# A change to a kernel

A Trainium2 kernel in raw Bass. Each change is traced through the code before it is run; then its result is given, and at the end why.

## The inputs

The reference program's inputs, by name, type and shape:

~~~text
L0_attn_x: float32 [4, 256, 256]
L0_attn_q_kernel: float32 [16, 256, 128]
L0_attn_kv_kernel: float32 [2, 8, 256, 128]
L0_attn_out_kernel: float32 [16, 128, 256]
L0_attn_q_norm_scale: float32 [128]
L0_attn_k_norm_scale: float32 [128]
L0_ffn_w_gate: float32 [256, 1024]
L0_ffn_w_up: float32 [256, 1024]
L0_ffn_w_down: float32 [1024, 256]
L1_attn_W_K: float32 [16, 128, 256]
L1_attn_W_Q: float32 [16, 128, 256]
L1_attn_W_V: float32 [16, 128, 256]
L1_attn_W_O: float32 [256, 2048]
L1_ffn_W1: float32 [1024, 256]
L1_ffn_W2: float32 [256, 1024]
L1_ffn_W3: float32 [1024, 256]
~~~

## The kernel

This version passes the check below. Parts that the changes do not touch are left out, as marked.

~~~python
from contextlib import ExitStack
import concourse.bass as bass
from concourse import mybir
F32 = mybir.dt.float32
F32R = mybir.dt.float32r
U8, U16 = mybir.dt.uint8, mybir.dt.uint16
ALU = mybir.AluOpType
ACT = mybir.ActivationFunctionType
AX_X = mybir.AxisListType.X
P = 128
D = 256
NC = D // P
TOK = 1024
TILES = TOK // P
DH = 128
PAIRS = 8
UNITS = 8 * PAIRS
HID = 1024
LN_EPS = 1e-5
RMS_EPS = 1e-6
ATTN_SCALE = 0.08838834764831845
ROPE_BASE = 10000.0
HIGH = 3.0e38
MASKED = -1.0e30
WA = (1024, 1536)
WA_FFN = 2048
WB = 512
WB_FFN = 1024
FIRST_SLOT, LOOP_FROM, LOOP_STEP, LOOPS, LAST_SLOT = -5, 11, 16, 3, 70
FIRST_TAIL = UNITS - 8 + 7
TAIL_SLOT = UNITS - 4
SECOND_OUTPUT_FROM, SECOND_OUTPUT_TQ = UNITS - 10, UNITS - 6
HI_HI, HI_LO, LO_HI = (0, 0), (0, 1), (1, 0)
PASSES = (HI_HI, HI_LO, LO_HI)
def live(it, c):
    return it is not None or 0 <= c < UNITS
def need(eng, sem, it, c, per=1):
    if it is not None:
        eng.wait_ge(sem, it * (LOOP_STEP * per) + max(c, 1))
    elif c > 0:
        eng.wait_ge(sem, c)
def need_pairs(eng, sem, it, c, per_pair):
    if it is not None:
        eng.wait_ge(sem, it * (2 * per_pair) + c)
    elif c > 0:
        eng.wait_ge(sem, c)
def build(nc, x_in, wa, wax, wb, wdown0, w2t, consts, scales, out):
    with ExitStack() as ctx:
        def sb(name, shape, dt=F32):
            return ctx.enter_context(nc.sbuf_tensor(name, shape, dt))
        def sem(name):
            return ctx.enter_context(nc.semaphore(name))
        bank = [ctx.enter_context(nc.psum_tensor(f"bank{i}", [P, 512], F32)) for i in range(8)]
        S_BANK, PJ_BANK, TQ_BANK, PT_BANK, O_BANK, OP_BANK = 0, 2, 4, 5, 6, 7
        x = sb("x", [P, TILES, D])
        xT = [sb("xT_hi", [P, NC, TOK], F32R), sb("xT_lo", [P, NC, TOK], F32R)]
        xn = sb("xn", [P, 4, D])
        raw_a = sb("raw_a", [P, 2, 1536])
        raw_b = sb("raw_b", [P, 2, WB_FFN])
        a_w = [[sb(f"a_{part}{s}", [P, WA_FFN], F32R) for part in ("hi", "lo")] for s in range(2)]
        b_w = [[sb(f"b_{part}{s}", [P, WB_FFN], F32R) for part in ("hi", "lo")] for s in range(2)]
        qk = sb("qk", [P, 4, TOK])
        v = sb("v", [P, 2, TILES, 2 * DH])
        enc = [sb("enc_hi", [P, 2, TOK], F32R), sb("enc_lo", [P, 2, TOK], F32R)]
        scores = sb("scores", [P, 2, 384])
        probs = sb("probs", [P, 4, 384])
        probs_t = sb("probs_t", [P, 2, 384])
        negmax = sb("negmax", [P, 2, 2])
        rowsum = sb("rowsum", [P, 4, 2])
        rinv = sb("rinv", [P, 4, 2])
        sumsq = sb("sumsq", [P, 2, 3])
        meansq = sb("meansq", [P, 2, 3])
        rms_r = sb("rms_r", [P, TILES, 3])
        rot_a = sb("rot_a", [P, 2, 384])
        rot_b = sb("rot_b", [P, 2, 384])
        cos_t = sb("cos_t", [P, 2, 3, DH])
        sin_t = sb("sin_t", [P, 2, 3, DH])
        cst = sb("cst", [P, 1536])
        scl = sb("scl", [P, 4, DH])
        ident = cst[:, 0:128]
        mask = [cst[:, 768:1152], cst[:, 1152:1536]]
        cos_c = cst[:, 256:512].rearrange("p (i d) -> p i d", i=2)
        sin_c = cst[:, 512:768].rearrange("p (i d) -> p i d", i=2)
        had = cst[:, 128:256]
        zero = sb("zero", [P, 1])
        neg_half = sb("neg_half", [P, TILES])
        ln_stats = sb("ln_stats", [P, 4, 6])
        ln_mv = sb("ln_mv", [P, TILES, 2])
        ln_ve = sb("ln_ve", [P, TILES])
        ln_r = sb("ln_r", [P, TILES])
        gate = sb("gate", [P, 2, 512])
        squares = gate[:, 0, 0:384]
        hid = qk[:, :, :].rearrange("p (b h) t -> p b (h t)", b=2).rearrange("p b (j t) -> p b j t", j=4)
        mag = v[:, 0, :, :].rearrange("p t d -> p (t d)").rearrange("p (j t) -> p j t", j=4)
        hid_late = [v[:, 1, :, :].rearrange("p t d -> p (t d)").rearrange("p (j t) -> p j t", j=4),
                    sb("hid_last", [P, 4, 512])]
        hid_last = hid_late[1]
        work = sb("work", [P, 2560])
        flags = work[:, 0:1024].bitcast(U8).rearrange("p (n t) -> p n t", t=512)
        sums = work[:, 1024:1536].bitcast(U8).rearrange("p (n t) -> p n t", t=512)
        votes = work[:, 1536:2048].bitcast(U8).rearrange("p (n t) -> p n t", t=512)
        flags2, sums2, votes2 = (a.bitcast(U16) for a in (flags, sums, votes))
        encf = [e[:, :, :].rearrange("p h t -> p (h t)").rearrange("p (j t) -> p j t", j=4) for e in enc]
        w2_a = sb("w2_a", [P, 8, D])
        w2_b = work[:, 0:8 * D].rearrange("p (a d) -> p a d", d=D)
        s_x = [sem(f"x_loaded{i}") for i in range(4)]
        s_ident, s_rope, s_mask = sem("identity_loaded"), sem("rotation_loaded"), sem("masks_loaded")
        s_scl, s_w2 = sem("scales_loaded"), sem("w2_loaded")
        s_zero, s_half, s_scq = (sem(n) for n in ("zero_set", "half_set", "qscale_made"))
        s_sin, s_cos, s_second = (sem(n) for n in ("sin_made", "cos_made", "second_head_tables"))
        ln = {n: sem("ln_" + n) for n in ("stats", "mv", "ve", "r", "xn", "turned", "hi", "lo")}
        names = ("scores", "max", "exp", "rinv", "pnorm", "pt", "ptev", "pv", "ehi", "elo", "op", "opadd",
                 "proj", "vproj", "qkev", "vev", "sq", "ss", "ms", "rp", "rot", "radd", "roped", "tq", "tqev",
                 "a0hi", "a0", "ahi", "a", "bhi", "b")
        at = [{n: sem(f"L{L}_{n}") for n in names} for L in range(2)]
        raw_as = [[sem(f"L{L}_raw_a{s}") for s in range(2)] for L in range(2)]
        raw_bs = [[sem(f"L{L}_raw_b{s}") for s in range(2)] for L in range(2)]
        fnames = ("whi", "w", "gate", "up", "silu", "h", "abs", "cmp", "hs", "hi", "lo", "whi2", "w2", "down", "xadd")
        ff = [{n: sem(f"F{f}_{n}") for n in fnames} for f in range(2)]
        s_late, s_late_hi, s_late_lo = (sem("late_columns_" + n) for n in ("loaded", "high", "low"))
        s_bf, s_hadmm, s_hadev = (sem(n) for n in ("butterfly", "had_product", "w2_made"))
        s_out = sem("stored")
        def ffn_pieces(f):
            rest, main = WA_FFN - WA[f], WA[f]
            late = [[(f"x{s}", s, main + c, c) for c in range(0, rest, 512)] for s in range(2)]
            first = [("a9", 1, c, c) for c in range(0, main, 512)]
            ps = first + late[1] if f == 0 else late[0] + late[1] + first
            if f == 1:
                ps += [(f"b{s}", s, c, c) for s in range(2) for c in (0, 512)]
            return ps
        pieces = [ffn_pieces(f) for f in range(2)]
        POOL_PIECES = 2
        def pieces_until(f, last):
            return max(i + 1 for i, p in enumerate(pieces[f]) if p[0] == last)
        def need_pieces(eng, f, last):
            n = pieces_until(f, last)
            if f == 0 and n > POOL_PIECES:
                eng.wait_ge(ff[0]["w2"], n - POOL_PIECES)
            else:
                eng.wait_ge(ff[f]["w"], n)
        def ln_dve_bn(dve, st, t):
            nc.vector.bn_stats(ln_stats[:, t % 4, :], x[:, t, :]).then_inc(ln["stats"], 1)
        def ln_dve_aggr(dve, st, t):
            dve.wait_ge(ln["stats"], 8 * st + t + 1)
            nc.vector.bn_aggr(ln_mv[:, t, :], ln_stats[:, t % 4, :]).then_inc(ln["mv"], 1)
        def ln_dve_ve(dve, st, t):
            dve.wait_ge(ln["mv"], 8 * st + t + 1)
            nc.vector.tensor_scalar(ln_ve[:, t:t + 1], ln_mv[:, t, 1:2], LN_EPS, None, ALU.add).then_inc(ln["ve"], 1)
        def ln_dve_stats(dve, st, *tiles):
            for step in (ln_dve_bn, ln_dve_aggr, ln_dve_ve):
                for t in tiles:
                    step(dve, st, t)
        def ln_dve_stats_two(dve, st, t):
            for step in (ln_dve_bn, ln_dve_aggr):
                for i in (t, t + 1):
                    step(dve, st, i)
            dve.wait_ge(ln["mv"], 8 * st + t + 2)
            nc.vector.tensor_scalar(ln_ve[:, t:t + 2].unsqueeze(2), ln_mv[:, t:t + 2, 1:2], LN_EPS, None,
                                    ALU.add).then_inc(ln["ve"], 2)
        def ln_pool_two(pool, st, t):
            pool.wait_ge(ln["ve"], 8 * st + t + 2)
            nc.gpsimd.tensor_tensor(ln_r[:, t:t + 2], ln_ve[:, t:t + 2], neg_half[:, 0:2], ALU.pow).then_inc(ln["r"], 2)
        def ln_pool(pool, st, t):
            i = 8 * st + t
            pool.wait_ge(ln["ve"], i + 1)
            nc.gpsimd.tensor_tensor(ln_r[:, t:t + 1], ln_ve[:, t:t + 1], neg_half[:, 0:1], ALU.pow).then_inc(ln["r"], 1)
        def ln_dve_scale(dve, st, t):
            i = 8 * st + t
            dve.wait_ge(ln["r"], i + 1)
            if i >= 4:
                dve.wait_ge(ln["turned"], i - 3)
            nc.vector.tensor_scalar(xn[:, t % 4, :], x[:, t, :], ln_mv[:, t, 0:1], ln_r[:, t:t + 1],
                                    ALU.subtract, ALU.mult).then_inc(ln["xn"], 1)
        def ln_pe(pe, st, t, bk):
            i = 8 * st + t
            pe.wait_ge(ln["xn"], i + 1)
            for c in range(NC):
                mm = pe.transpose(bank[bk][:, c * P:(c + 1) * P], xn[:, t % 4, c * P:(c + 1) * P], ident)
            mm.then_inc(ln["turned"], 1)
        def ln_act(act, st, t, bk):
            i = 8 * st + t
            act.wait_ge(ln["turned"], i + 1)
            src = bank[bk][:, 0:D].rearrange("p (c t) -> p c t", c=NC)
            nc.scalar.copy(xT[0][:, :, t * P:(t + 1) * P], src).then_inc(ln["hi"], 1)
        def ln_dve_lo(dve, st, t, bk):
            i = 8 * st + t
            dve.wait_ge(ln["hi"], i + 1)
            src = bank[bk][:, 0:D].rearrange("p (c t) -> p c t", c=NC)
            nc.vector.tensor_tensor(xT[1][:, :, t * P:(t + 1) * P], src, xT[0][:, :, t * P:(t + 1) * P].bitcast(F32),
                                    ALU.subtract).then_inc(ln["lo"], 1)
        def output_bank(m):
            if m < SECOND_OUTPUT_FROM or m % 2:
                return bank[OP_BANK]
            return bank[TQ_BANK if m >= SECOND_OUTPUT_TQ else PJ_BANK]
        def pe_scores(pe, L, it, c):
            s = at[L]
            if live(it, c):
                u = c % 8
                b, hh = u // 2, u % 2
                need(pe, s["max"], it, 2 * c - 2, 2)
                if L == 0:
                    need(pe, s["tqev"], it, c - hh + 2)
                    q, k = hh, 2
                else:
                    need(pe, s["qkev"], it, c - u + 4 * (b // 2) + 2 * hh + 2)
                    q, k = 2 * hh, 2 * hh + 1
                ps = bank[S_BANK + c % 2]
                t0 = b * D
                pe.matmul(ps[:, 0:128], qk[:, q, t0:t0 + 128], qk[:, k, t0:t0 + 128], start=True, stop=True)
                pe.matmul(ps[:, 128:384], qk[:, q, t0 + 128:t0 + 256], qk[:, k, t0:t0 + 256],
                          start=True, stop=True).then_inc(s["scores"], 1)
        def pe_output(pe, L, it, c):
            s = at[L]
            m = c - 6
            if live(it, m):
                t, slot = m % 8, (m // 8) % 2
                need(pe, s["elo"], it, m - t % 2 + 2)
                if t == 0:
                    need_pairs(pe, s["b"], it, 4 * (m // 8 + 1), 4)
                if m == SECOND_OUTPUT_FROM:
                    pe.wait_ge(s["rot" if L == 0 else "qkev"], UNITS - 1)
                elif m == SECOND_OUTPUT_TQ:
                    pe.wait_ge(s["tqev" if L == 0 else "vev"], UNITS)
                elif m > SECOND_OUTPUT_FROM:
                    pe.wait_ge(s["opadd"], m - 1)
                else:
                    need(pe, s["opadd"], it, m)
                for i, (h, (l, r)) in enumerate([(h, p) for h in range(2) for p in PASSES]):
                    mm = pe.matmul(output_bank(m)[:, 0:D], enc[l][:, h, t * P:(t + 1) * P],
                                   b_w[slot][r][:, h * D:(h + 1) * D], start=i == 0, stop=i == 5)
                mm.then_inc(s["op"], 1)
        def pe_turn_probs(pe, L, it, c):
            s = at[L]
            m = c - 2
            if live(it, m):
                need(pe, s["pnorm"], it, 2 * m + 2, 2)
                need(pe, s["ptev"], it, m)
                for j in range(3):
                    mm = pe.transpose(bank[PT_BANK][:, j * P:(j + 1) * P], probs[:, m % 4, j * P:(j + 1) * P], ident)
                mm.then_inc(s["pt"], 1)
        def pe_values(pe, L, it, c):
            s = at[L]
            m = c - 3
            if live(it, m):
                u = m % 8
                b, hh = u // 2, u % 2
                vc = 0 if L == 0 else hh * DH
                need(pe, s["ptev"], it, m + 1)
                need(pe, s["vev"], it, m - hh + 2)
                need(pe, s["elo"], it, m)
                pe.matmul(bank[O_BANK][:, 0:256], v[:, m // 8 % 2, 2 * b, vc:vc + DH], probs_t[:, m % 2, 0:256],
                          start=True, stop=False, skip_group_check=True)
                pe.matmul(bank[O_BANK][:, 128:256], v[:, m // 8 % 2, 2 * b + 1, vc:vc + DH], probs_t[:, m % 2, 256:384],
                          start=False, stop=True, skip_group_check=True).then_inc(s["pv"], 1)
        def pe_turn_heads(pe, L, it, c):
            s = at[L]
            if L == 0:
                m = c + 3
                if live(it, m):
                    need(pe, s["roped"], it, m + 1)
                    need(pe, s["tqev"], it, m)
                    for j in range(3):
                        mm = pe.transpose(bank[TQ_BANK][:, j * P:(j + 1) * P], rot_a[:, m % 2, j * P:(j + 1) * P], ident)
                    mm.then_inc(s["tq"], 1)
        def pe_slot(pe, L, it, c):
            s = at[L]
            if c >= TAIL_SLOT:
# ... lines 268 to 271 left out
                pe_turn_heads(pe, L, it, c)
                return
            if not (L == 1 and it is None and c < 2):
                pe_scores(pe, L, it, c)
            m = c + 5
            if live(it, m):
                t, slot = m % 8, (m // 8) % 2
                if t == 0:
                    if it is None and m == 0:
                        pe.wait_ge(s["a0"], 1 if L == 0 else 4)
                    else:
                        need_pairs(pe, s["a"], it, 4 * (m // 8), 4)
                if it is None and m < 8:
                    ready = m + 1 if L == 0 else 4 * (m // 4 + 1)
                    pe.wait_ge(ln["lo"], 16 * L + ready)
                ps = bank[PJ_BANK + m % 2]
                if L == 0:
                    need(pe, s["rot"], it, m - 1)
                    for i, (g, (l, r)) in enumerate([(g, p) for g in range(NC) for p in PASSES]):
                        mm = pe.matmul(ps[:, :], xT[l][:, g, t * P:(t + 1) * P], a_w[slot][r][:, g * 512:(g + 1) * 512],
                                       start=i == 0, stop=i == 5)
                else:
                    half, w = t // 4, t % 4
                    need(pe, s["qkev"], it, m - 1)
                    for i, (g, (l, r)) in enumerate([(g, p) for g in range(NC) for p in PASSES]):
                        mm = pe.matmul(ps[:, :], a_w[slot][l][:, g * 768 + w * P:g * 768 + (w + 1) * P],
                                       xT[r][:, g, half * 512:(half + 1) * 512], start=i == 0, stop=i == 5)
                mm.then_inc(s["proj"], 1)
            pe_output(pe, L, it, c)
            if L == 1:
                m = c + 5
                if live(it, m):
                    t, slot = m % 8, (m // 8) % 2
                    if it is None and m < 8:
                        pe.wait_ge(ln["lo"], 16 + 4 * (m // 4 + 1))
                    need(pe, s["vev"], it, m)
                    for i, (g, (l, r)) in enumerate([(g, p) for g in range(NC) for p in PASSES]):
                        mm = pe.matmul(bank[TQ_BANK][:, 0:D], xT[l][:, g, t * P:(t + 1) * P],
                                       a_w[slot][r][:, g * 768 + 512:(g + 1) * 768], start=i == 0, stop=i == 5)
                    mm.then_inc(s["vproj"], 1)
            pe_turn_probs(pe, L, it, c)
            pe_values(pe, L, it, c)
            pe_turn_heads(pe, L, it, c)
            if c == TAIL_SLOT - 1:
                pe_scores(pe, L, it, TAIL_SLOT)
        def act_turned(act, L, it, m):
            s = at[L]
            if live(it, m):
                need(act, s["pt"], it, m + 1)
                need(act, s["pv"], it, m - 1)
                nc.scalar.copy(probs_t[:, m % 2, :], bank[PT_BANK][:, 0:384]).then_inc(s["ptev"], 1)
        def act_slot(act, L, it, c):
            s = at[L]
            if c <= TAIL_SLOT:
                act_turned(act, L, it, c - 3)
            m = c - 4
            if live(it, m):
                u = m % 8
                b, hh = u // 2, u % 2
                need(act, s["pv"], it, m + 1)
                need(act, s["op"], it, m - hh - 6)
                nc.scalar.copy(enc[0][:, hh, b * D:(b + 1) * D], bank[O_BANK][:, 0:D]).then_inc(s["ehi"], 1)
            m = c + 4
            if live(it, m):
                t = m % 8
                need(act, s["proj"], it, m + 1)
                if L == 0:
                    need(act, s["ss"], it, m)
                    nc.scalar.activation(squares, bank[PJ_BANK + m % 2][:, 0:384], ACT.Square).then_inc(s["sq"], 1)
                    need(act, s["pv"], it, m - t % 2 - 14)
                    nc.scalar.copy(v[:, m // 8 % 2, t, 0:DH], bank[PJ_BANK + m % 2][:, 384:512]).then_inc(s["vev"], 1)
                else:
                    half, w = t // 4, t % 4
                    need(act, s["scores"], it, m - t + 4 * half - 4)
                    if it is None and m in (0, 2):
                        act.wait_ge(ff[0]["down"], 4 + 2 * m)
                    nc.scalar.copy(qk[:, w, half * 512:(half + 1) * 512], bank[PJ_BANK + m % 2][:, :]).then_inc(s["qkev"], 1)
                    if it is None and m == 3:
                        ln_act(act, 2, 6, LN2_BANK[6])
                        ln_act(act, 2, 7, LN2_BANK[7])
                    need(act, s["vproj"], it, m + 1)
                    need(act, s["pv"], it, m - t % 2 - 14)
                    if it is None and m == 0:
                        act.wait_ge(ff[0]["cmp"], 12)
                    elif it is None and m == 8:
                        act.wait_ge(ff[0]["down"], 12)
                    nc.scalar.copy(v[:, m // 8 % 2, t, :], bank[TQ_BANK][:, 0:D]).then_inc(s["vev"], 1)
            if L == 0:
                m = c + 2
                if live(it, m):
                    t = m % 8
                    need(act, s["tq"], it, m + 1)
                    need(act, s["scores"], it, m - t % 2 - 6)
                    nc.scalar.copy(qk[:, 0:3, t * P:(t + 1) * P],
                                   bank[TQ_BANK][:, 0:384].rearrange("p (a t) -> p a t", a=3)).then_inc(s["tqev"], 1)
            if c >= TAIL_SLOT:
                act_turned(act, L, it, c - 2)
            if live(it, c):
                need(act, s["pt"], it, c - 3)
                for r, (c0, c1) in enumerate(((0, 128), (128, 384))):
                    need(act, s["max"], it, 2 * c + 1 + r, 2)
                    nc.scalar.activation(probs[:, c % 4, c0:c1], scores[:, c % 2, c0:c1], ACT.Exp,
                                         bias=negmax[:, c % 2, r:r + 1], scale=-1.0,
                                         accum_out=rowsum[:, c % 4, r:r + 1]).then_inc(s["exp"], 1)
        def dve_normalise(dve, L, it, c):
            s, m = at[L], c - 1
            if live(it, m):
                need(dve, s["exp"], it, 2 * m + 2, 2)
                nc.vector.reciprocal(rinv[:, m % 4, :], rowsum[:, m % 4, :]).then_inc(s["rinv"], 1)
                need(dve, s["rinv"], it, m + 1)
                for r, (c0, c1) in enumerate(((0, 128), (128, 384))):
                    nc.vector.tensor_scalar(probs[:, m % 4, c0:c1], probs[:, m % 4, c0:c1], rinv[:, m % 4, r:r + 1], None,
                                            ALU.mult).then_inc(s["pnorm"], 1)
        def dve_residual(dve, L, it, c):
            s, m = at[L], c - 7
            if live(it, m):
                need(dve, s["op"], it, m + 1)
                nc.vector.tensor_tensor(x[:, m % 8, :], output_bank(m)[:, 0:D], x[:, m % 8, :], ALU.add).then_inc(s["opadd"], 1)
        def dve_enc_lo(dve, L, it, c):
            s, m = at[L], c - 4
            if live(it, m):
                w = m % 8
                need(dve, s["ehi"], it, m + 1)
                dst = slice((w // 2) * D, (w // 2 + 1) * D)
                nc.vector.tensor_tensor(enc[1][:, w % 2, dst], bank[O_BANK][:, 0:D], enc[0][:, w % 2, dst].bitcast(F32),
                                        ALU.subtract).then_inc(s["elo"], 1)
        def dve_scores_wait(dve, L, it, c):
            s = at[L]
            if live(it, c):
                need(dve, s["scores"], it, c + 1)
                need(dve, s["exp"], it, 2 * c - 2, 2)
                if L == 0:
                    need(dve, s["rp"], it, c - c % 2 + 2)
        def dve_maxima(dve, L, it, c):
            s = at[L]
            if live(it, c):
                b, hh = c % 8 // 2, c % 2
                for r, (c0, c1) in enumerate(((0, 128), (128, 384))):
                    scale = rms_r[:, 2 * b + r, hh:hh + 1] if L == 0 else -float(DH) ** -0.5
                    nc.vector.tensor_tensor_reduce(out=scores[:, c % 2, c0:c1], in0=bank[S_BANK + c % 2][:, c0:c1],
                                                   in1=mask[L][:, c0:c1], scale=scale, scalar=HIGH, op0=ALU.add, op1=ALU.min,
                                                   accum_out=negmax[:, c % 2, r:r + 1]).then_inc(s["max"], 1)
        def dve_slot(dve, L, it, c):
            s = at[L]
            if c < TAIL_SLOT:
                dve_normalise(dve, L, it, c)
                dve_residual(dve, L, it, c)
                dve_scores_wait(dve, L, it, c)
                dve_enc_lo(dve, L, it, c)
                dve_maxima(dve, L, it, c)
            else:
                if c < UNITS:
                    dve_residual(dve, L, it, c)
                    dve_enc_lo(dve, L, it, c)
                    dve_scores_wait(dve, L, it, c)
                    dve_maxima(dve, L, it, c)
                    dve_normalise(dve, L, it, c)
                return
            m = c + 4
            if live(it, m):
                t = m % 8
                if L == 0:
                    ps = bank[PJ_BANK + m % 2]
                    need(dve, s["sq"], it, m + 1)
                    nc.vector.reduce_sum(sumsq[:, m % 2, :], squares.rearrange("p (a d) -> p a d", a=3),
                                         AX_X).then_inc(s["ss"], 1)
                    need(dve, s["vev"], it, m + 1)
                    need(dve, s["tq"], it, m - 1)
                    nc.vector.tensor_tensor(rot_a[:, m % 2, :], ps[:, 0:384],
                                            cos_t[:, t % 2, :, :].rearrange("p a d -> p (a d)"), ALU.mult)
                    need(dve, s["ss"], it, m + 1)
                    need(dve, s["rp"], it, m - 1)
                    nc.vector.tensor_scalar(meansq[:, m % 2, :], sumsq[:, m % 2, :], 1.0 / DH, RMS_EPS,
                                            ALU.mult, ALU.add).then_inc(s["ms"], 1)
                    need(dve, s["radd"], it, m - 1)
                    nc.vector.tensor_tensor(
                        rot_b[:, m % 2, :].rearrange("p (a h d) -> p a h d", a=3, h=2),
                        ps[:, 0:384].rearrange("p (a h d) -> p a h d", a=3, h=2)[:, :, ::-1, :],
                        sin_t[:, t % 2, :, :].rearrange("p a (h d) -> p a h d", h=2), ALU.mult).then_inc(s["rot"], 1)
        def split(hi, lo, src, eng, s_hi, wait, s_lo):
            nc.gpsimd.tensor_tensor(hi, src, zero[:, 0:1].broadcast_to(list(src.shape)), ALU.add).then_inc(s_hi, 1)
            wait()
            nc.gpsimd.tensor_tensor(lo, src, hi.bitcast(F32), ALU.subtract).then_inc(s_lo, 1)
        def pool_slot(pool, L, it, c):
            s = at[L]
            if L == 0:
                m = c + 3
                if live(it, m):
                    t = m % 8
                    need(pool, s["ms"], it, m + 1)
                    need(pool, s["max"], it, 2 * (m - t % 2) - 12, 2)
                    nc.gpsimd.tensor_tensor(rms_r[:, t, :], meansq[:, m % 2, :], neg_half[:, 0:3], ALU.pow).then_inc(s["rp"], 1)
                    need(pool, s["rot"], it, m + 1)
                    nc.gpsimd.tensor_tensor(rot_a[:, m % 2, :], rot_a[:, m % 2, :], rot_b[:, m % 2, :],
                                            ALU.add).then_inc(s["radd"], 1)
                    need(pool, s["radd"], it, m + 1)
                    need(pool, s["rp"], it, m + 1)
                    nc.gpsimd.tensor_tensor(rot_a[:, m % 2, 256:384], rot_a[:, m % 2, 256:384],
                                            rms_r[:, t, 2:3].broadcast_to([P, DH]), ALU.mult).then_inc(s["roped"], 1)
            m = c + 5
            second = L == 1 and it is None and -2 <= c < 2
            if second or (it is not None or 8 <= m < 64) and m % 2 == 0:
                pair, part = (1, c + 2) if second else (m // 8 + 1, m % 8 // 2)
# ... lines 475 to 497 left out
        def slots(eng, L, body, head, tail):
            for c in range(FIRST_SLOT, LOOP_FROM):
                body(eng, L, None, c)
                head(c)
            with eng.Fori(0, LOOPS) as it:
                for j in range(LOOP_STEP):
                    body(eng, L, it, LOOP_FROM + j)
            for c in range(LOOP_FROM + LOOP_STEP * LOOPS, LAST_SLOT + 1):
                body(eng, L, None, c)
                tail(c - FIRST_TAIL)
        def pe_gate_up(pe, f, k, tiles=range(4)):
# ... lines 509 to 511 left out
            for j in tiles:
# ... lines 513 to 528 left out
                elif i == 0:
                    pe.wait_ge(L["max"], 2 * UNITS)
                    if f == 1:
                        pe.wait_ge(s_hadev, 4)
                elif i == 1:
                    pe.wait_ge(L["rot" if f == 0 else "qkev"], UNITS)
                else:
                    pe.wait_ge(L["ptev"], UNITS)
                    pe.wait_ge(ln["lo"], base + 4)
                for up in range(2):
# ... lines 539 to 544 left out
                if k == 0:
                    for tile in ((4,), (5, 6), (7,), ())[j]:
                        if tile == 4:
                            pe.wait_ge(L["elo"], UNITS)
                        elif tile == 5:
                            pe.wait_ge(L["opadd"], UNITS)
                        else:
                            pe.wait_ge(ln["lo"], base + tile - 1)
                        ln_pe(pe, 2 * f + 1, tile, 6 + tile % 2)
        def hidden(f, k, j):
            return hid_late[k - 2][:, j, :] if f == 0 and k >= 2 else hid[:, k % 2, j, :]
# ... lines 556 to 583 left out
        def down_bank(f, d):
            return (bank[6], bank[7], *((bank[0], bank[1]) if f == 0 else (bank[2], bank[3])))[d % (2 if d < 12 else 4)]
        def pe_last_down0(pe, tt):
            if tt == 0:
                pe.wait_ge(ff[0]["xadd"], 12)
                pe.wait_ge(ff[0]["h"], 16)
            for j in range(4):
                if tt == 0:
                    pe.wait_ge(ff[0]["hs"], 12 + j + 1)
                mm = pe.matmul(down_bank(0, 12 + tt)[:, 0:D], hidden(0, 3, j)[:, tt * P:(tt + 1) * P],
                               raw_b[:, 1, j * D:(j + 1) * D], start=j == 0, stop=j == 3)
            mm.then_inc(ff[0]["down"], 1)
# ... lines 596 to 609 left out
        def pe_hadamard(pe, q):
            pe.wait_ge(at[1]["max"], 2 * UNITS)
            pe.wait_ge(s_bf, 6)
            if q >= 2:
                pe.wait_ge(s_hadev, q - 1)
            pe.matmul(bank[S_BANK + q % 2][:, :], had, w2_b[:, 2 * q:2 * q + 2, :].rearrange("p a d -> p (a d)"),
                      start=True, stop=True).then_inc(s_hadmm, 1)
        LN2_BANK = (2, 3, 4, 5, 6, 7, 5, 6)
        def pe_ffn0(pe):
# ... lines 619 to 630 left out
        def pe_ffn1(pe):
            pe_gate_up(pe, 1, 0)
            for k in range(1, 4):
                pe_gate_up(pe, 1, k, (0, 1))
                pe_down(pe, 1, k - 1)
                pe_gate_up(pe, 1, k, (2, 3))
            pe_last_down1(pe)
        def act_silu(act, f, i):
            s = ff[f]
            act.wait_ge(s["gate"], i + 1)
            if i >= 2:
                act.wait_ge(s["h"], i - 1)
            nc.scalar.activation(gate[:, i % 2, :], bank[2 * (i % 3)][:, :], ACT.Silu).then_inc(s["silu"], 1)
# ... lines 644 to 656 left out
        def act_hi(act, k, tiles=range(4)):
            if k == 0:
                act.wait_ge(at[1]["op"], UNITS)
            else:
                act.wait_ge(ff[1]["down"], 4 * k)
            for j in tiles:
                act.wait_ge(ff[1]["h"], 4 * k + j + 1)
                nc.scalar.copy(encf[0][:, j, :], hid[:, k % 2, j, :]).then_inc(ff[1]["hi"], 1)
        def act_hadamard(act, q):
            act.wait_ge(s_hadmm, q + 1)
            nc.scalar.mul(w2_a[:, 2 * q:2 * q + 2, :].rearrange("p a d -> p (a d)"), bank[S_BANK + q % 2][:, :],
                          float(HID) ** -0.5).then_inc(s_hadev, 1)
        def act_abs(act, i):
            k, j = i // 4, i % 4
            act.wait_ge(ff[0]["h"], i + 1)
            if i == 0:
                act.wait_ge(at[0]["pv"], UNITS)
            elif k and j == 0:
                act.wait_ge(ff[0]["cmp"], 3 * k)
            nc.scalar.activation(mag[:, j, :], hidden(0, k, j), ACT.Abs).then_inc(ff[0]["abs"], 1)
# ... lines 677 to 707 left out
        def dve_hidden(dve, f, i):
# ... lines 709 to 712 left out
            if i == 0:
                dve.wait_ge(at[f]["scores"], UNITS)
            if i == 8 and f == 0:
                dve.wait_ge(at[0]["pv"], UNITS)
            if k >= 2 and f == 1:
                dve.wait_ge(s["hi"], 4 * k - 8 + j + 1)
# ... lines 719 to 735 left out
        def dve_xadd(dve, f, k, tt):
            s = ff[f]
            d, t = 4 * k + tt, 4 * (k // 2) + tt
            dve.wait_ge(s["down"], d + 1)
            nc.vector.tensor_tensor(x[:, t, :], down_bank(f, d)[:, 0:D], x[:, t, :], ALU.add).then_inc(s["xadd"], 1)
            if f == 0 and k == 1:
                dve.wait_ge(s["xadd"], d + 1)
                ln_dve_stats(dve, 2, t)
        s_sum, s_vote = sem("beaten_sums"), sem("votes")
        def dve_compare(dve, k, n):
            s = ff[0]
            dve.wait_ge(s["abs"], 4 * k + (3 if n == 0 else 4))
            if n < 2:
                a, b = mag[:, 0:2, :], mag[:, 2 + n, :].unsqueeze(1).broadcast_to([P, 2, 512])
            else:
                a, b = mag[:, 0::2, :], mag[:, 1::2, :]
            nc.vector.tensor_tensor(flags[:, 2 * n:2 * n + 2, :], a, b, ALU.is_ge).then_inc(s["cmp"], 1)
        def dve_count(dve, k, step):
            if step == 0:
                dve.wait_ge(ff[0]["cmp"], 3 * k + 3)
                nc.vector.tensor_scalar(flags2[:, 6:8, :], flags2[:, 4:6, :], -1.0, 257.0, ALU.mult, ALU.add).then_inc(s_sum, 1)
                nc.vector.tensor_tensor(sums2[:, 0:2, :], flags2[:, 0:2, :], flags2[:, 2:4, :], ALU.add).then_inc(s_sum, 1)
                nc.vector.tensor_tensor(sums2[:, 2:4, :], flags2[:, 0:4:2, :], flags2[:, 1:4:2, :], ALU.add).then_inc(s_sum, 1)
            else:
                dve.wait_ge(s_sum, 3 * k + 3)
                nc.vector.tensor_tensor(votes2[:, 0:2, :], sums2[:, 0:2, :], flags2[:, 4:8:2, :], ALU.add).then_inc(s_vote, 1)
                nc.vector.tensor_tensor(votes2[:, 2:4, :], sums2[:, 2:4, :], flags2[:, 7:3:-2, :], ALU.add).then_inc(s_vote, 1)
        def dve_keep(dve, k, half):
            j = 2 * half
            dve.wait_ge(s_vote, 2 * k + half + 1)
            h = hidden(0, k, slice(j, j + 2))
            nc.vector.scalar_tensor_tensor(out=h, in0=votes[:, j:j + 2, :], scalar=1.5, in1=h, op0=(ALU.is_ge, ALU.is_lt)[half],
                                           op1=ALU.mult).then_inc(ff[0]["hs"], 2)
        def act_piece(act, n):
            hi, _, source = piece_views(act, 0, n)
            nc.scalar.copy(hi, source).then_inc(ff[0]["whi2"], 1)
        def dve_piece(dve, n):
            hi, lo, source = piece_views(dve, 0, n)
            dve.wait_ge(ff[0]["whi2"], n - POOL_PIECES + 1)
            nc.vector.tensor_tensor(lo, source, hi.bitcast(F32), ALU.subtract).then_inc(ff[0]["w2"], 1)
        A0 = WA[1] // 4
        def act_next_a(act):
            act.wait_ge(raw_as[1][0], 16)
            act.wait_ge(ff[0]["up"], 12)
            for part in range(4):
                cs = slice(part * A0, (part + 1) * A0)
                nc.scalar.copy(a_w[0][0][:, cs], raw_a[:, 0, cs]).then_inc(at[1]["a0hi"], 1)
        def dve_next_a(dve, *parts):
            for part in parts:
                cs = slice(part * A0, (part + 1) * A0)
                dve.wait_ge(at[1]["a0hi"], part + 1)
                nc.vector.tensor_tensor(a_w[0][1][:, cs], raw_a[:, 0, cs], a_w[0][0][:, cs].bitcast(F32),
                                        ALU.subtract).then_inc(at[1]["a0"], 1)
        def dve_ffn0(dve):
            dve_ln_hidden(dve, 0)
# ... lines 791 to 826 left out
        def dve_ffn1_lo(dve, k, tiles=range(4)):
            s = ff[1]
            for j in tiles:
                dve.wait_ge(s["hi"], 4 * k + j + 1)
                nc.vector.tensor_tensor(encf[1][:, j, :], hid[:, k % 2, j, :], encf[0][:, j, :].bitcast(F32),
                                        ALU.subtract).then_inc(s["lo"], 1)
        def dve_ffn1(dve):
            dve_ln_hidden(dve, 1)
# ... lines 835 to 849 left out
        def piece_views(eng, f, n):
            what, slot, col, src = pieces[f][n]
            L = at[f]
# ... lines 853 to 857 left out
            elif what == "a9":
                eng.wait_ge(raw_as[f][1], 16 * 5)
                eng.wait_ge(L["proj"], UNITS)
                if f == 1:
                    eng.wait_ge(L["vproj"], UNITS)
                source, dst = raw_a[:, slot, src:src + 512], a_w[slot]
            else:
                eng.wait_ge(L["op"], UNITS - 8 * (1 - slot))
                eng.wait_ge(s_hadev, 4)
                a = 4 * slot + src // D
# ... lines 868 to 870 left out
        def pool_piece(pool, f, n):
            hi, lo, source = piece_views(pool, f, n)
            split(hi, lo, source, pool, ff[f]["whi"], lambda: pool.wait_ge(ff[f]["whi"], n + 1), ff[f]["w"])
        def pool_piece_lo(pool, f, n):
            hi, lo, source = piece_views(pool, f, n)
            pool.wait_ge(ff[f]["whi"], n + 1)
            nc.gpsimd.tensor_tensor(lo, source, hi.bitcast(F32), ALU.subtract).then_inc(ff[f]["w"], 1)
        def late_tile(part, j):
            return part.rearrange("p (u c) -> p u c", u=2)[:, :, j * P:(j + 1) * P]
        def act_late_hi(act, j):
            act.wait_ge(s_late, 32)
            src = late_tile(hid_last[:, 0:2, :].rearrange("p j t -> p (j t)"), j)
            nc.scalar.copy(late_tile(a_w[0][0][:, HID:2 * HID], j), src).then_inc(s_late_hi, 1)
        def pool_late_lo(pool, j):
            pool.wait_ge(s_late_hi, j + 1)
            src = late_tile(hid_last[:, 0:2, :].rearrange("p j t -> p (j t)"), j)
            hi = late_tile(a_w[0][0][:, HID:2 * HID], j).bitcast(F32)
            nc.gpsimd.tensor_tensor(late_tile(a_w[0][1][:, HID:2 * HID], j), src, hi, ALU.subtract).then_inc(s_late_lo, 1)
        def act_piece_hi(act, f, n):
            hi, _, source = piece_views(act, f, n)
            nc.scalar.copy(hi, source).then_inc(ff[f]["whi"], 1)
        def pool_tail(pool, f):
            def tail(t):
                if t >= 0:
                    ln_pool(pool, 2 * f + 1, t)
                if f == 0:
                    if t == 0:
                        pool_late_lo(pool, 0)
                    elif t >= 5:
                        pool_late_lo(pool, t - 4)
                    if t == 7:
                        pool_piece_lo(pool, 0, 0)
                        pool_piece_lo(pool, 0, 1)
            return tail
        def pool_head0(c):
            if c in (-3, -2):
                ln_pool_two(nc.gpsimd, 0, 10 + 2 * c)
        def pool_head(c):
# ... lines 909 to 914 left out
            if 5 <= c <= 10:
# ... lines 916 to 922 left out
                nc.gpsimd.tensor_tensor(b[:, :, n % 2, :], a[:, :, 0, :], a[:, :, 1, :],
                                        (ALU.add, ALU.subtract)[n % 2]).then_inc(s_bf, 1)
            if 9 <= c <= 10:
                pool_piece(nc.gpsimd, 1, c - 9)
        block = ctx.enter_context(nc.Block())
        @block.sync
        def _(sp):
# ... lines 930 to 932 left out
            for L in range(2):
                s = at[L]
                def load_a(it, pair):
                    slot = pair % 2
                    if L == 1 and it is None and pair < 2:
                        if pair == 1:
                            need_pieces(sp, 0, "a9")
                    if it is None and pair == 2:
                        sp.wait_ge(s["a0"], 1 if L == 0 else 4)
                    else:
                        need_pairs(sp, s["a"], it, 4 * (pair - 2), 4)
                    n = pair if it is None else it * 2 + pair
                    if not (L == 0 and it is None and pair == 0):
                        sp.dma_start(raw_a[:, slot, 0:WA[L]], wa[L][n]).then_inc(raw_as[L][slot], 16)
                def load_b(it, pair):
                    slot = pair % 2
                    n = pair if it is None else it * 2 + pair
                    if L == 1 and it is None and pair < 2:
                        sp.wait_ge(ff[0]["down"], 12 + 4 * pair)
                    if it is not None or pair < PAIRS:
                        need_pairs(sp, s["b"], it, 4 * (pair - 1), 4)
                        sp.dma_start(raw_b[:, slot, 0:WB], wb[L][n]).then_inc(raw_bs[L][slot], 16)
                def load(it, pair):
                    load_a(it, pair)
                    load_b(it, pair)
# ... lines 958 to 965 left out
                def load_late():
                    late = (WA_FFN - WA[L]) // 512
                    for h in range(2):
                        sp.dma_start(hid_last[:, late * h:late * (h + 1), :].rearrange("p j t -> p (j t)"),
                                     wax[L][h]).then_inc(s_late, 16)
# ... lines 971 to 1017 left out
        QA = WA[0] // 4
        @block.scalar
        def _(act):
# ... lines 1021 to 1025 left out
            act.wait_ge(raw_as[0][0], 16)
            nc.scalar.copy(a_w[0][0][:, 0:WA[0]], raw_a[:, 0, 0:WA[0]]).then_inc(at[0]["a0hi"], 1)
            for t in range(2):
                ln_act(act, 0, t, 4 + t)
            act.wait_ge(s_sin, 1)
            nc.scalar.copy(sin_t[:, :, 1, :], sin_t[:, :, 0, :]).then_inc(s_second, 1)
            act.wait_ge(s_cos, 1)
            nc.scalar.copy(cos_t[:, :, 1, :], cos_t[:, :, 0, :]).then_inc(s_second, 1)
            for L in range(2):
                def head(c):
                    if L == 0 and c == -4:
# ... lines 1037 to 1039 left out
                        for part in range(4):
                            cs = slice(part * QA, (part + 1) * QA)
                            nc.scalar.copy(a_w[1][0][:, cs], raw_a[:, 1, cs]).then_inc(at[0]["ahi"], 1)
                    elif L == 0 and -2 <= c < 2:
                        ln_act(act, 0, c + 6, 6 + c % 2)
# ... lines 1045 to 1047 left out
                def tail(t):
                    if 2 <= t < 6:
                        if t == 2:
                            act.wait_ge(at[L]["proj"], UNITS)
                            if L == 1:
                                act.wait_ge(at[L]["vproj"], UNITS)
                        ln_act(act, 2 * L + 1, t - 2, PJ_BANK + t % 2)
                    if L == 1 and 2 <= t < 6:
# ... lines 1056 to 1065 left out
        def _(dve):
# ... lines 1067 to 1069 left out
            ln_dve_scale(dve, 0, 1)
            dve.wait_ge(at[0]["a0hi"], 1)
            nc.vector.tensor_tensor(a_w[0][1][:, 0:WA[0]], raw_a[:, 0, 0:WA[0]], a_w[0][0][:, 0:WA[0]].bitcast(F32),
                                    ALU.subtract).then_inc(at[0]["a0"], 1)
            ln_dve_lo(dve, 0, 0, 4)
            ln_dve_lo(dve, 0, 1, 5)
# ... lines 1076 to 1089 left out
            for L in range(2):
                def tail(t):
# ... lines 1092 to 1098 left out
                    if t > 0:
                        dve_residual(dve, L, None, c)
                        ln_dve_scale(dve, st, t - 1)
                    dve.wait_ge(at[L]["opadd"], UNITS - 8 + t + 1)
                    ln_dve_bn(dve, st, t)
                    if 2 <= t < 6:
# ... lines 1105 to 1107 left out
                def head(c):
# ... lines 1109 to 1124 left out
                    if L == 0 and -3 <= c < 1:
                        cs = slice((c + 3) * QA, (c + 4) * QA)
                        dve.wait_ge(at[0]["ahi"], c + 4)
                        nc.vector.tensor_tensor(a_w[1][1][:, cs], raw_a[:, 1, cs], a_w[1][0][:, cs].bitcast(F32),
                                                ALU.subtract).then_inc(at[0]["a"], 1)
                    if L == 1 and c == -4:
                        dve_count(dve, 3, 1)
# ... lines 1132 to 1147 left out
        def _(pe):
# ... lines 1149 to 1151 left out
            for L in range(2):
# ... lines 1153 to 1175 left out
                def tail(t):
                    if L == 1 and 1 <= t < 5:
                        pe_hadamard(pe, t - 1)
                    if 1 <= t < 5:
                        if t == 1:
                            pe.wait_ge(at[L]["rot" if L == 0 else "qkev"], UNITS)
                            pe.wait_ge(at[L]["opadd"], SECOND_OUTPUT_TQ - 1)
                        elif t >= 3:
                            pe.wait_ge(ln["lo"], 8 * (2 * L + 1) + t - 2)
                        ln_pe(pe, 2 * L + 1, t - 1, PJ_BANK + (t - 1) % 2)
# ... lines 1186 to 1206 left out
def kernel(**inputs):
# ... lines 1208 to 1211 left out
    def rows(w):
        return w.reshape(NC, P, -1).transpose(1, 0, 2)
# ... lines 1214 to 1218 left out
    def by_four(w):
        return w.reshape(D, 2, P, 4).transpose(0, 1, 3, 2).reshape(D, 2, 4 * P)
# ... lines 1221 to 1238 left out
    d = {n: nc.dram_tensor(f"in_{n}", v.shape, F32, kind="ExternalInput").ap() for n, v in arrays.items()}
    out = nc.dram_tensor("out", (TOK, D), F32, kind="ExternalOutput").ap()
# ... lines 1241 to 1245 left out
~~~

## The check

Each version is built for the chip and then run in the instruction-level simulator with its race detector on. The run must end, and the outputs must be finite and agree with the reference within bounds. A version can fail by a data race, a semaphore race, a deadlock, NaN or inf, wrong values, a read of memory that it has not written, or a refusal by the build. The simulator fills memory that was never written with NaN and refuses most reads of bytes that still belong to an earlier tile.

## Change 1, to the kernel above

~~~diff
--- before.py
+++ after.py
@@ -30,6 +30,7 @@
 FIRST_TAIL = UNITS - 8 + 7
 TAIL_SLOT = UNITS - 4
 SECOND_OUTPUT_FROM, SECOND_OUTPUT_TQ = UNITS - 10, UNITS - 6
+SPLIT_VALUES = UNITS - 8
 HI_HI, HI_LO, LO_HI = (0, 0), (0, 1), (1, 0)
 PASSES = (HI_HI, HI_LO, LO_HI)
 def live(it, c):
@@ -44,6 +45,8 @@
         eng.wait_ge(sem, it * (2 * per_pair) + c)
     elif c > 0:
         eng.wait_ge(sem, c)
+def in_parts(L, it, m):
+    return L == 1 and (it is not None or m < SPLIT_VALUES)
 def build(nc, x_in, wa, wax, wb, wdown0, w2t, consts, scales, out):
     with ExitStack() as ctx:
         def sb(name, shape, dt=F32):
@@ -71,10 +74,6 @@
         sumsq = sb("sumsq", [P, 2, 3])
         meansq = sb("meansq", [P, 2, 3])
         rms_r = sb("rms_r", [P, TILES, 3])
-        rot_a = sb("rot_a", [P, 2, 384])
-        rot_b = sb("rot_b", [P, 2, 384])
-        cos_t = sb("cos_t", [P, 2, 3, DH])
-        sin_t = sb("sin_t", [P, 2, 3, DH])
         cst = sb("cst", [P, 1536])
         scl = sb("scl", [P, 4, DH])
         ident = cst[:, 0:128]
@@ -102,6 +101,19 @@
         flags2, sums2, votes2 = (a.bitcast(U16) for a in (flags, sums, votes))
         encf = [e[:, :, :].rearrange("p h t -> p (h t)").rearrange("p (j t) -> p j t", j=4) for e in enc]
         w2_a = sb("w2_a", [P, 8, D])
+        with ExitStack() as first_layer:
+            def sb0(name, shape):
+                return first_layer.enter_context(nc.sbuf_tensor(name, shape, F32))
+            rot_a = sb0("rot_a", [P, 2, 384])
+            rot_b = sb0("rot_b", [P, 2, 384])
+            cos_t = sb0("cos_t", [P, 2, 3, DH])
+            sin_t = sb0("sin_t", [P, 2, 3, DH])
+        v_early = sb("v_early", [P, 2, 2, 512], F32R)
+        turned = sb("turned", [P, 2, 2, 256], F32R)
+        def v_part(part, slot, e):
+            if e < 2:
+                return v_early[:, slot, part, e * D:(e + 1) * D]
+            return b_w[slot][part][:, WB + (e - 2) * D:WB + (e - 1) * D]
         w2_b = work[:, 0:8 * D].rearrange("p (a d) -> p a d", d=D)
         s_x = [sem(f"x_loaded{i}") for i in range(4)]
         s_ident, s_rope, s_mask = sem("identity_loaded"), sem("rotation_loaded"), sem("masks_loaded")
@@ -111,7 +123,7 @@
         ln = {n: sem("ln_" + n) for n in ("stats", "mv", "ve", "r", "xn", "turned", "hi", "lo")}
         names = ("scores", "max", "exp", "rinv", "pnorm", "pt", "ptev", "pv", "ehi", "elo", "op", "opadd",
                  "proj", "vproj", "qkev", "vev", "sq", "ss", "ms", "rp", "rot", "radd", "roped", "tq", "tqev",
-                 "a0hi", "a0", "ahi", "a", "bhi", "b")
+                 "a0hi", "a0", "ahi", "a", "bhi", "b", "pthi", "ptlo", "vhi", "vlo")
         at = [{n: sem(f"L{L}_{n}") for n in names} for L in range(2)]
         raw_as = [[sem(f"L{L}_raw_a{s}") for s in range(2)] for L in range(2)]
         raw_bs = [[sem(f"L{L}_raw_b{s}") for s in range(2)] for L in range(2)]
@@ -221,6 +233,8 @@
                     pe.wait_ge(s["rot" if L == 0 else "qkev"], UNITS - 1)
                 elif m == SECOND_OUTPUT_TQ:
                     pe.wait_ge(s["tqev" if L == 0 else "vev"], UNITS)
+                    if L == 1:
+                        pe.wait_ge(s["vlo"], UNITS // 2)
                 elif m > SECOND_OUTPUT_FROM:
                     pe.wait_ge(s["opadd"], m - 1)
                 else:
@@ -235,6 +249,8 @@
             if live(it, m):
                 need(pe, s["pnorm"], it, 2 * m + 2, 2)
                 need(pe, s["ptev"], it, m)
+                if L == 1:
+                    need(pe, s["ptlo"], it, m if it is not None else min(m, SPLIT_VALUES))
                 for j in range(3):
                     mm = pe.transpose(bank[PT_BANK][:, j * P:(j + 1) * P], probs[:, m % 4, j * P:(j + 1) * P], ident)
                 mm.then_inc(s["pt"], 1)
@@ -248,8 +264,15 @@
                 need(pe, s["ptev"], it, m + 1)
                 need(pe, s["vev"], it, m - hh + 2)
                 need(pe, s["elo"], it, m)
-                pe.matmul(bank[O_BANK][:, 0:256], v[:, m // 8 % 2, 2 * b, vc:vc + DH], probs_t[:, m % 2, 0:256],
-                          start=True, stop=False, skip_group_check=True)
+                if in_parts(L, it, m):
+                    need(pe, s["ptlo"], it, m + 1)
+                    need_pairs(pe, s["vlo"], it, (m - hh + 2) // 2, 4)
+                    for i, (l, r) in enumerate(PASSES):
+                        pe.matmul(bank[O_BANK][:, 0:256], v_part(l, m // 8 % 2, b)[:, vc:vc + DH], turned[:, r, m % 2, :],
+                                  start=i == 0, stop=False, skip_group_check=True)
+                else:
+                    pe.matmul(bank[O_BANK][:, 0:256], v[:, m // 8 % 2, 2 * b, vc:vc + DH], probs_t[:, m % 2, 0:256],
+                              start=True, stop=False, skip_group_check=True)
                 pe.matmul(bank[O_BANK][:, 128:256], v[:, m // 8 % 2, 2 * b + 1, vc:vc + DH], probs_t[:, m % 2, 256:384],
                           start=False, stop=True, skip_group_check=True).then_inc(s["pv"], 1)
         def pe_turn_heads(pe, L, it, c):
@@ -305,6 +328,7 @@
                     if it is None and m < 8:
                         pe.wait_ge(ln["lo"], 16 + 4 * (m // 4 + 1))
                     need(pe, s["vev"], it, m)
+                    need_pairs(pe, s["vlo"], it, (m + 1) // 2, 4)
                     for i, (g, (l, r)) in enumerate([(g, p) for g in range(NC) for p in PASSES]):
                         mm = pe.matmul(bank[TQ_BANK][:, 0:D], xT[l][:, g, t * P:(t + 1) * P],
                                        a_w[slot][r][:, g * 768 + 512:(g + 1) * 768], start=i == 0, stop=i == 5)
@@ -319,7 +343,11 @@
             if live(it, m):
                 need(act, s["pt"], it, m + 1)
                 need(act, s["pv"], it, m - 1)
-                nc.scalar.copy(probs_t[:, m % 2, :], bank[PT_BANK][:, 0:384]).then_inc(s["ptev"], 1)
+                if in_parts(L, it, m):
+                    nc.scalar.copy(turned[:, 0, m % 2, :], bank[PT_BANK][:, 0:256]).then_inc(s["pthi"], 1)
+                    nc.scalar.copy(probs_t[:, m % 2, 256:384], bank[PT_BANK][:, 256:384]).then_inc(s["ptev"], 1)
+                else:
+                    nc.scalar.copy(probs_t[:, m % 2, :], bank[PT_BANK][:, 0:384]).then_inc(s["ptev"], 1)
         def act_slot(act, L, it, c):
             s = at[L]
             if c <= TAIL_SLOT:
@@ -355,6 +383,8 @@
                         act.wait_ge(ff[0]["cmp"], 12)
                     elif it is None and m == 8:
                         act.wait_ge(ff[0]["down"], 12)
+                    if t % 2 == 0:
+                        nc.scalar.copy(v_part(0, m // 8 % 2, t // 2), bank[TQ_BANK][:, 0:D]).then_inc(s["vhi"], 1)
                     nc.scalar.copy(v[:, m // 8 % 2, t, :], bank[TQ_BANK][:, 0:D]).then_inc(s["vev"], 1)
             if L == 0:
                 m = c + 2
@@ -395,6 +425,12 @@
                 dst = slice((w // 2) * D, (w // 2 + 1) * D)
                 nc.vector.tensor_tensor(enc[1][:, w % 2, dst], bank[O_BANK][:, 0:D], enc[0][:, w % 2, dst].bitcast(F32),
                                         ALU.subtract).then_inc(s["elo"], 1)
+        def dve_turned_lo(dve, L, it, m):
+            s = at[L]
+            if live(it, m) and in_parts(L, it, m):
+                need(dve, s["pthi"], it, m + 1)
+                nc.vector.tensor_tensor(turned[:, 1, m % 2, :], bank[PT_BANK][:, 0:256], turned[:, 0, m % 2, :].bitcast(F32),
+                                        ALU.subtract).then_inc(s["ptlo"], 1)
         def dve_scores_wait(dve, L, it, c):
             s = at[L]
             if live(it, c):
@@ -416,6 +452,7 @@
             if c < TAIL_SLOT:
                 dve_normalise(dve, L, it, c)
                 dve_residual(dve, L, it, c)
+                dve_turned_lo(dve, L, it, c - 3)
                 dve_scores_wait(dve, L, it, c)
                 dve_enc_lo(dve, L, it, c)
                 dve_maxima(dve, L, it, c)
@@ -430,6 +467,10 @@
             m = c + 4
             if live(it, m):
                 t = m % 8
+                if L == 1 and t % 2 == 0:
+                    need_pairs(dve, s["vhi"], it, m // 2 + 1, 4)
+                    nc.vector.tensor_tensor(v_part(1, m // 8 % 2, t // 2), bank[TQ_BANK][:, 0:D],
+                                            v_part(0, m // 8 % 2, t // 2).bitcast(F32), ALU.subtract).then_inc(s["vlo"], 1)
                 if L == 0:
                     ps = bank[PJ_BANK + m % 2]
                     need(dve, s["sq"], it, m + 1)
~~~

### Trace

1. The diff, in order.
 - Constants: `SPLIT_VALUES = 56`; `in_parts` is true for L=1 when in the loop or m < 56.
 - `rot_a`, `rot_b`, `cos_t`, `sin_t` move to an inner ExitStack after `w2_a`; `v_early` and `turned` follow it. `v_part` maps e<2 to `v_early`, else to `b_w[slot][part]` columns 512:1024.
 - New semaphores: `pthi`, `ptlo`, `vhi`, `vlo`.
 - PE: `pe_output` gains a `vlo` wait at m=58; `pe_turn_probs` a `ptlo` wait; `pe_values` three F32R matmuls into O_BANK (6); vproj a `vlo` wait before TQ_BANK (4).
 - ACT: `act_turned` becomes two copies out of PT_BANK (5); an extra copy out of TQ_BANK on even t.
 - DVE: `dve_turned_lo` reads PT_BANK; an L=1 branch reads TQ_BANK and writes the low part of v.

2. Space. Four old tensors: 2·384·4 = 3072 bytes each, 12288 together. New: `v_early` 2·2·512·4 = 8192 and `turned` 2·2·256·4 = 4096, 12288 together. The new pair takes exactly the bytes released, so no growth.

3. Are the shared bytes still in use when L=1 writes them? The first write is the ACT copy to `v_early` at L=1, m=0. Before it, ACT ran `need(act, s["tq"], it, m + 1)` to m=63 in L=0. PE's transpose m=63 waited `roped` 64, and Pool's `roped` follows its `rot` wait, which follows DVE's reads of `cos_t` and `sin_t`. The chain covers all four old tensors. `turned` is first written by ACT later still. Ordered.

4. `b_w` width. It is `[P, WB_FFN]` = 1024, so e=3 ends at 512+512 = 1024: in bounds. Layer weights use columns 0:512. FFN1's b pieces write 512:1024 after `L["op"], UNITS - 8 * (1 - slot)`. For slot 0 that is op 56, after pv 56, so the last split reads (m=48..55) are done. For slot 1 it is op 64; output m=58 waits `vlo` 32, so the unread pair-7 writes are done too. No clash.

5. Counts of `vhi`/`vlo`: four per pair, m=0,2,...,62, total 32. `pe_values` m=0: (0-0+2)//2 = 1; m=5: (5-1+2)//2 = 3, tile 4's value. Loop, it=1, j=0: c=11, m=8: 8+5 = 13, and tile 24 is number 13. Vproj m=1: (1+1)//2 = 1; m=2: 1; m=3: 2. Each covers every even tile before m. DVE's last is c=59, m=63, before the tail's return. The counts agree.

6. Counts of `pthi`/`ptlo`: one per unit 0..55. Last loop slot c=58: ACT and DVE take c-3 = 55, PE values 55, transpose 56 waits `ptlo` 32+24 = 56. At c=59 the unit is 56, outside `in_parts`, and `min(m, SPLIT_VALUES)` holds the wait at 56. No wait exceeds its supply.

7. `turned` reuse. ACT unit m waits pv m-1, so PE has read unit m-2 in the same half; that PE read waited on `ptlo` m-1, so DVE's read of the high part is also past. The low write follows `pthi`. Closed for SBUF.

8. Arithmetic. The first F32R matmul has start=True over 0:256, the next two accumulate, and the F32 one adds on 128:256. This matches transposes (q0,k0), (q1,k0), (q1,k1). Operands are [128,128] and [128,256], F32R both, shapes `pe_output` already uses. PSUM output is fp32. Values are right, as hi·hi+hi·lo+lo·hi.

9. Cycle? PE slot c vproj m=c+5 may wait the `vlo` of tile c+4, from DVE slot c. That needs scores c (earlier in PE slot c), `pthi` c-3 and `vhi` from ACT slot c, which need PE slot c-1. No steady-state cycle. In the L=1 head, DVE body(-4) now blocks on `vhi` 1, and ACT there waits `cmp` 12 and vproj 1; the DVE head and PE head that interleave the end of FFN0 are partly left out, so this is not decided.

10. PSUM bank 5 among engines. ACT issues:
 `nc.scalar.copy(turned[:, 0, m % 2, :], bank[PT_BANK][:, 0:256]).then_inc(s["pthi"], 1)`
 `nc.scalar.copy(probs_t[:, m % 2, 256:384], bank[PT_BANK][:, 256:384]).then_inc(s["ptev"], 1)`
 DVE does `need(dve, s["pthi"], it, m + 1)` then reads `bank[PT_BANK][:, 0:256]`. For m=0: once `pthi` is 1, DVE may read bank 5 while ACT's second copy reads bank 5 in the same 128 partitions. Does DVE wait `ptev`? No. Does ACT wait `ptlo` before its second copy? No. PE's waits for both come later and order only its next write. The Trainium skill's PSUM page says that two different engines on one bank and quadrant at once raise a collision, ScalarE read against VectorE read and disjoint columns included. Not closed.

11. Bank 4 has the same form, and earlier. ACT m=0 copies TQ_BANK with `vhi`, then at once `nc.scalar.copy(v[:, m // 8 % 2, t, :], bank[TQ_BANK][:, 0:D])` with `vev`. DVE waits only `need_pairs(dve, s["vhi"], it, m // 2 + 1, 4)` and reads `bank[TQ_BANK][:, 0:D]`. No `vev` wait lies between. DVE is already parked at that wait in slot -4, with little before it, so its read starts about when ACT's second 256-column copy does. Overlap is likely.

12. Do the older pairs behave so? `dve_enc_lo` waits `ehi`, after which ACT reads O_BANK no more for that unit. In L=0, DVE does `need(dve, s["vev"], it, m + 1)`, ACT's last read of the PJ bank, before its own read. `ln_dve_lo` waits the only ACT read. The printed old ACT/DVE pairs on a bank are ordered; the two new ones are not. PE against the readers stays ordered: transposes wait `ptev` and `ptlo`, vproj waits `vev` and `vlo`.

13. Weighing. SBUF aliasing, counts, shapes and arithmetic close. Left are two unordered ACT/DVE read pairs, on banks 4 and 5, met first at L=1, m=0, and repeated. The reads alone do not corrupt a modelled value, so a detector that ignores read-against-read would let this through. The unseen head interleave leaves some chance of a hang. The forecast is a PSUM bank conflict between ACT's `vev` copy and DVE's `vlo` read.

Verdict before the run: it fails with a data race (chance of passing: 36 in 100).

### Result

The version failed with a data race.

~~~text
PsumBankConflict: PSUM bank conflict (core 0): DVE READ(bank4) and the earlier Activation READ(bank4) both use PSUM bank 4, partitions 0-31, and nothing orders them: the earlier instruction is Activation instruction #527 and engine DVE is only synchronized with Activation instructions through #526.
Prior Instruction I-1796 : ACT TensorCopy out=[dt.float32@v_set:[[4096, 128], [1, 256]]] in=[dt.float32@bank4_set:[[512, 128], [1, 256]]]  update:S[L1_vev]++1
Current Instruction I-3840 : DVE TensorTensor wait:S[L1_vhi]>=1 out=[dt.float32r@v_early_set+512:[[2048, 128], [1, 256]]] in=[dt.float32@bank4_set:[[512, 128], [1, 256]], dt.float32@v_early_set:[[2048, 128], [1, 256]]] op=AluOpType.subtract  update:S[L1_vlo]++1
~~~

## Trying a fix

Step 11 found this: Activation #527 is I-1796, the `vev` copy from bank 4; DVE's I-3840 waits only `L1_vhi`, covering Activation through #526. Step 10's `pthi` pair on bank 5 is the same slip. DVE must also wait `vev` and `ptev`, count `m + 1`.

~~~diff
--- before.py
+++ after.py
@@ -430,4 +430,5 @@
             if live(it, m) and in_parts(L, it, m):
                 need(dve, s["pthi"], it, m + 1)
+                need(dve, s["ptev"], it, m + 1)
                 nc.vector.tensor_tensor(turned[:, 1, m % 2, :], bank[PT_BANK][:, 0:256], turned[:, 0, m % 2, :].bitcast(F32),
                                         ALU.subtract).then_inc(s["ptlo"], 1)
@@ -470,4 +471,5 @@
                 if L == 1 and t % 2 == 0:
                     need_pairs(dve, s["vhi"], it, m // 2 + 1, 4)
+                    need(dve, s["vev"], it, m + 1)
                     nc.vector.tensor_tensor(v_part(1, m // 8 % 2, t // 2), bank[TQ_BANK][:, 0:D],
                                             v_part(0, m // 8 % 2, t // 2).bitcast(F32), ALU.subtract).then_inc(s["vlo"], 1)
~~~

Each new wait counts ACT's last read of the bank for that tile or unit, so DVE's read follows both copies. ACT issues `vev` and `ptev` directly after `vhi` and `pthi` with no wait between, so no new cycle arises. PE's next writes still wait for both readers. The left-out head of layer 1 and the values after the first conflict remain untested, but the printed counts and buffer reuse hold, so passing is likely. Chance of passing: 79 in 100.

The patched version passed the check.

The run confirms that the bank 4 wait cures the reported conflict and that the layer still ends with right values; the patched version was not run on a chip. The `ptev` hunk for bank 5 was not tested alone, so it is not proven by itself. Given up is DVE's subtraction beside ACT's second copy. Another place to mend is ACT, which could wait `vlo` and `ptlo` before its second copies; this was not run, and in the head of layer 1 it rests on left-out lines.

## Why change 1 failed

The Trainium skill's PSUM page gives the rule: two engines that access one bank and quadrant at the same time collide, ScalarE read against VectorE read included. Before the change, ACT alone read each layer 1 value tile and each turned probability tile, so a wait by PE for that one reader was enough.

On hardware the fault bites where the reads overlap: the page measured an error status and wrong data. How often they would overlap here was not measured.

The trace in hindsight. Step 11 decided it, with the missing `vev` wait at m=0.

Step 5 is false in one place. It says, of the `vhi`/`vlo` counts, "DVE's last is c=59, m=63". With `t % 2 == 0` the last `vlo` is m=62, at c=58; m=63 raises none. The total of 32 stands.

Step 11's "already parked" and "Overlap is likely" rest on left-out lines; the message needs only the missing order. Step 4's column range for the b pieces also leans on left-out lines.

Step 10's bank 5 pair is by the code a second real fault; no run reported it, and the patched version orders it too. Step 13's doubt about read against read is settled: the checker reports it. Step 9's doubt about a hang is settled for the patched version, which ran to its end with the same waits and two more.

To carry over. When a change gives a PSUM bank a reader on another engine, check that every two accesses by different engines to the same bank and quadrant are ordered, one way or the other, reads against reads included. A wait for the instruction that delivers an SBUF operand does not cover a read of the bank that its engine issues afterwards.
